# A change to a kernel

A Trainium2 kernel in Tile for eight cores. Each change is traced through the code before it is run; then its result is given, and at the end why.

## The inputs

From the reference program:

~~~python
kernel_name = 'mk_conv_seq_d2_conv_nchw256_8c8d96'
~~~

The reference program's inputs, by name, type and shape, before any split over the cores:

~~~text
x: bfloat16 [4, 256, 64, 64]
L0_conv_w1: bfloat16 [128, 256, 7, 7]
L0_conv_b1: bfloat16 [128]
L0_conv_w2: bfloat16 [49, 128, 1, 1]
L0_conv_b2: bfloat16 [49]
L1_conv_w1: bfloat16 [64, 256, 1, 1]
L1_conv_g1: bfloat16 [64]
L1_conv_b1: bfloat16 [64]
L1_conv_w2: bfloat16 [64, 64, 3, 3]
L1_conv_g2: bfloat16 [64]
L1_conv_b2: bfloat16 [64]
L1_conv_w3: bfloat16 [256, 64, 1, 1]
L1_conv_g3: bfloat16 [256]
L1_conv_b3: bfloat16 [256]
~~~

## The kernel

This version passes the check below. Parts that the changes do not touch are left out, as marked.

~~~python
from contextlib import ExitStack
import ml_dtypes
import numpy as np
from concourse import bass, mybir
from concourse.kernels.custom_comms.operand import get_peer_info
from concourse.libnrt import ArmIdentity
BF = mybir.dt.bfloat16
F32 = mybir.dt.float32
ALU = mybir.AluOpType
ACT = mybir.ActivationFunctionType
ET = mybir.EngineType
AX = mybir.AxisListType
EPS = 1e-5
PAIRS = [((1, 1), (1, 2)), ((2, 1), (2, 2)), ((1, 3), (2, 3)), ((3, 1), (3, 2)), ((3, 3),)]
NT = {1: 4, 2: 4, 3: 3}
BOTH, TOP, BOT = 0, 1, 2
PHASE = {
    (0, 0): [(0, BOTH), (1, BOTH)],
    (0, 1): [(0, BOT), (1, BOT), (2, BOTH)],
    (1, 0): [(1, BOTH), (3, BOTH)],
    (1, 1): [(1, BOT), (2, BOT), (3, BOT), (4, BOTH)],
}
def input_shard_spec():
    return {
        "x": (("core_a", "core_b"), None, None, None),
        "L0_conv_w1": (None, "hbm", None, None),
    }
def _consts():
    bf = ml_dtypes.bfloat16
    ident = np.eye(128, dtype=np.float32)
    zsel = np.zeros((128, 8, 15, 32), np.float32)
    for u in range(7):
# ... lines 33 to 43 left out
    for k in range(49):
        fold[k, BOTH, k] = fold[64 + k, BOTH, k] = 1
        fold[k, TOP, k] = 1
        fold[64 + k, BOT, k] = 1
    cb = np.concatenate([ident, mask.reshape(128, 32), fold.reshape(128, 147)], 1).astype(bf)
    f2 = np.tile(np.eye(64, dtype=np.float32), (2, 2))
    selp = np.zeros((128, 3), np.float32)
# ... lines 51 to 53 left out
    for p in range(2):
        for r in range(8):
            for slot in range(2):
# ... lines 57 to 59 left out
                sel3[p, 7 * r + 2 * t + 1 : 7 * r + 2 + 5 * t, 3 * slot + 2] = n
    cf = np.stack([np.concatenate([ident, f2, selp, sel3[p]], 1) for p in range(2)]).astype(np.float32)
    hm = np.ones((2, 128, 2), np.float32)
    hm[0, 64:, 0] = 0
    hm[1, :64, 1] = 0
    return cb, cf, zsel[:49].reshape(49, -1).astype(bf), hm
def kernel(tc, ins, outs):
# ... lines 67 to 76 left out
    half = pid % 2
    pp = es.enter_context(tc.sbuf_pool(name="persist", bufs=1))
    RN = [pp.tile([128, 3, 512 * n], BF, name=f"near{k}") for k, n in enumerate((1, 1, 2, 2, 2))]
    RF = [pp.tile([128, 4, 512], BF, name=f"far{k}") for k in range(8)]
    ev = [pp.tile([16 if i < 2 else 56, 128], F32, name=f"every{i}") for i in range(3)]
    W1 = pp.tile([128, 49, 64], BF, name="W1")
    EH = [pp.tile([128, 64], F32, name=f"eh{i}") for i in range(2)]
# ... lines 84 to 92 left out
    cb = pp.tile([128, 128 + 32 + 147], BF, name="cb")
    cf = pp.tile([128, 256 + 9], F32, name="cf")
    zs = pp.tile([49, 8, 15, 32], BF, name="zs")
    hmask = pp.tile([128, 2], F32, name="hmask_t")
    ident = cb[:, 0:128]
    mask = cb[:, 128:160].rearrange("p (a b) -> p a b", a=2)
    fold = cb[:, 160:307].rearrange("p (a b) -> p a b", a=3)
    identf, foldf, selp, sel3 = cf[:, 0:128], cf[:, 128:256], cf[:, 256:259], cf[:, 259:265]
    xT = pp.tile([128, 4, 6, 256], BF, name="xT")
    w2T = pp.tile([128, 64], BF, name="w2T")
    w2Tp = pp.tile([128, 128], BF, name="w2Tp")
    bcol = pp.tile([128, 1], F32, name="bcol")
    w1cT = pp.tile([128, 2, 64], BF, name="w1cT")
    w3T = pp.tile([128, 256], BF, name="w3T")
    dgG = pp.tile([128, 2, 128], BF, name="dgG")
    w3dz = pp.tile([128, 2, 2, 128], BF, name="w3dz")
    w3z = pp.tile([128, 2, 256], BF, name="w3z")
    WB = pp.tile([128, 2, 3, 128], BF, name="WB")
    gb = pp.tile([128, 8], F32, name="gb")
    wp = es.enter_context(tc.sbuf_pool(name="wpool", bufs=2))
    dp = es.enter_context(tc.sbuf_pool(name="dpool", bufs=1))
    ps = es.enter_context(tc.psum_pool(name="ps", bufs=1))
    psB = es.enter_context(tc.psum_pool(name="psB", bufs=3))
    wide = []
    fixed = {}
    def bank(name, dt=F32):
        if name in fixed:
            return ps.tile([128, 512], dt, name=name, tag=fixed[name])
        if wide:
            wide.append(0)
            i = len(wide) % 5
            if i < 2:
                return ps.tile([128, 512 if dt == F32 else 1024], dt, name=name, tag=f"acc{i}")
        return psB.tile([128, 512 if dt == F32 else 1024], dt, name=name, tag="b")
    acc = {}
    wz = pp.tile([128, 512], BF, name="wz")
    epst = pp.tile([128, 1], F32, name="epst")
    def warm(n):
        b = bank("warm")
        for _ in range(n):
            nc.tensor.matmul(b[:], wz[:, 0:128], wz[:], start=True, stop=True)
    early_cm = tc.sbuf_pool(name="early", bufs=1)
    ep = early_cm.__enter__()
    xr = [ep.tile([128, 48, 64], BF, name=f"xr{m}") for m in range(2)]
    ras = [
# ... lines 138 to 152 left out
    def block(slot):
        return bass.ds(128 - half * 128 if slot else half * 128, 128)
    def load_x(m):
        nc.sync.dma_start(
            out=xr[m][:, bass.ds(8 - 6 * half, 38), :],
            in_=x[0, block(m), bass.ds(half * 26, 38), :],
        )
    w1d = ins["L0_conv_w1"]
    w1t = ep.tile([128, 128, 49], BF, name="w1raw")
    def load_w1(c0, c1):
        nc.sync.dma_start(
            out=w1t[:, c0:c1].rearrange("o c t -> o (c t)"),
            in_=w1d[:, c0:c1].rearrange("o c u v -> o (c u v)"),
        )
    w2raw = ep.tile([49, 128], BF, name="w2raw")
    b1c = ep.tile([128, 1], BF, name="b1c")
    b2c = ep.tile([128, 1], BF, name="b2c")
# ... lines 170 to 180 left out
    w1c = ep.tile([64, 256], BF, name="w1c")
# ... lines 182 to 186 left out
    w2c = ep.tile([64, 64, 9], BF, name="w2c")
# ... lines 188 to 190 left out
    w3c = ep.tile([128, 2, 64], BF, name="w3c")
# ... lines 192 to 198 left out
    gbr = ep.tile([128, 8], BF, name="gbr")
    for i, nm in enumerate(("g1", "b1", "g2", "b2")):
        for h in range(2):
            nc.sync.dma_start(
                out=gbr[h * 64 : h * 64 + 64, i : i + 1],
                in_=ins["L1_conv_" + nm].rearrange("(o a) -> o a", a=1),
            )
    for i, nm in enumerate(("g3", "b3")):
        for m in range(2):
            nc.sync.dma_start(
# ... lines 209 to 211 left out
    dummy = ep.tile([128, 1], F32, name="dummy")
    nc.scalar.copy(dummy[:], epst[:])
    warm(9)
    pw = bank("pw2", BF)
    nc.tensor.transpose(pw[:, 0:49], w2raw[:, :], ident[0:49, 0:49])
    nc.vector.tensor_copy(w2T[:, 0:49], pw[:, 0:49])
    nc.vector.tensor_copy(w2Tp[:, 64:113], pw[:, 0:49])
    def make_bias():
        pb = bank("pbias")
        nc.tensor.matmul(pb[:, 0:1], w2Tp[:], b1c[:], start=True, stop=True)
        nc.vector.tensor_tensor(bcol[:], pb[:, 0:1], b2c[:], ALU.add)
    G = {}
    W = [wp.tile([128, 49, 64], BF, name="W0", bufs=1), W1]
    nc.gpsimd.memset(W[0][:, :, 49:64], 0.0)
    def fuse(groups):
        for g in groups:
            if g < 5:
                b = ps.tile([128, 512], F32, name="pfuse", tag=f"acc{g}")
            else:
                b = bank("pfuse")
            n = min(8, 49 - 8 * g)
            for t in range(n):
                nc.tensor.matmul(
                    b[:, t * 64 : t * 64 + 64], w1t[:, :, 8 * g + t], w2T[:], start=True, stop=True
                )
            dst = W[0][:, 8 * g : 8 * g + n, 0:49]
            nc.scalar.copy(dst, b[:, 0 : n * 64].rearrange("p (t k) -> p t k", k=64)[:, :, 0:49])
    def send_weights():
        for arm in tc.SwitchCoreId([ET.Pool], n=128):
            peer = by_logical[arm.logical ^ 1]
            info = get_peer_info(arm.pa, peer.pa)
            cc.remote_dma(
                W[1][:].rearrange("p t k -> p (t k)"),
                W[0][:].rearrange("p t k -> p (t k)"),
                remote_sem=sem_w,
                pid=info.peer_pid,
                routing_id=info.peer_routing_id,
                dma_engine_mask=info.peer_dma_mask,
            )
    GE = {}
    def fuse_sums(m, part):
        wv = W[m][:].rearrange("p (u v) k -> p u v k", u=7)
        add = nc.vector.tensor_tensor
        def pairsum(name, n, bufs=2):
            return wp.tile([128, n, 3, 64], BF, name=name, bufs=bufs)
        if part == -1:
            ge = pairsum("GE", 4, 1)
            GE[m] = ge
            add(ge[:, 0:4:2], wv[:, 0:7:4, 0:6:2], wv[:, 0:7:4, 1:6:2], ALU.add)
        elif part == 0:
            ge = GE[m]
            add(ge[:, 1:4:2], wv[:, 2:7:4, 0:6:2], wv[:, 2:7:4, 1:6:2], ALU.add)
            xs = wp.tile([128, 2, 7, 64], BF, name="XS")
            add(xs[:], wv[:, 0:7:4], wv[:, 2:7:4], ALU.add)
            gx = pairsum("GX", 2, 1)
            add(gx[:], xs[:, :, 0:6:2], xs[:, :, 1:6:2], ALU.add)
            G[m, 1] = [(wv[:, 0], ge[:, 0]), (wv[:, 4], ge[:, 2])], [(wv[:, 2], ge[:, 1]), (wv[:, 6], ge[:, 3])], [
                (xs[:, 0], gx[:, 0]),
                (xs[:, 1], gx[:, 1]),
            ]
        elif part == 1:
            us = wp.tile([128, 3, 7, 64], BF, name="US")
            add(us[:], wv[:, 0:6:2], wv[:, 1:6:2], ALU.add)
            gu = pairsum("GU", 3, 1)
            add(gu[:], us[:, :, 0:6:2], us[:, :, 1:6:2], ALU.add)
            lvl2(m, 2, 2, (1,))
            zs_ = wp.tile([128, 2, 7, 64], BF, name="ZS")
            add(zs_[:, 0], us[:, 0], us[:, 1], ALU.add)
            add(zs_[:, 1], us[:, 2], wv[:, 6], ALU.add)
            gz = pairsum("GZ", 2, 1)
            add(gz[:], zs_[:, :, 0:6:2], zs_[:, :, 1:6:2], ALU.add)
            G[m, 2] = [(us[:, 0], gu[:, 0]), (us[:, 2], gu[:, 2])], [(us[:, 1], gu[:, 1]), G[m, 1][1][1]], [
                (zs_[:, 0], gz[:, 0]),
                (zs_[:, 1], gz[:, 1]),
            ]
        else:
            x3 = wp.tile([128, 7, 64], BF, name="X3")
            add(x3[:], wv[:, 1], wv[:, 3], ALU.add)
            go = pairsum("GO", 3)
            add(go[:], wv[:, 1:7:2, 0:6:2], wv[:, 1:7:2, 1:6:2], ALU.add)
            g3 = pairsum("G3", 1)
            add(g3[:, 0], x3[:, 0:6:2], x3[:, 1:6:2], ALU.add)
            G[m, 3] = [(wv[:, 1], go[:, 0]), (wv[:, 5], go[:, 2])], [(wv[:, 3], go[:, 1])], [
                (x3, g3[:, 0]),
                (wv[:, 5], go[:, 2]),
            ]
    def weight(m, a, b, psi, n, mv):
        if psi >= 3:
            psi, n = ((0, 0), (1, 0), (0, 1))[n]
        row, g = G[m, a][psi][n]
        if b == 2:
            return row[:, 6] if mv == 3 else g[:, mv]
        return row[:, 2 * mv + (b == 3)]
    D = {}
    OB = {1: 6, 2: 6, 3: 5}
    def blocks(t, a):
        ob = OB[a]
        return t[:, 0 : 11 if a < 3 else 10], t[:, 0:5], t[:, 1 : ob], t[:, ob : ob + 5]
    def dtag(m, a, b):
        if 3 not in (a, b):
            return f"D{a}{b}"
        if a == 3 and b < 3:
            return f"D{1 + m}{b}"
        return f"D{min(a, 2) if b == 3 and a < 3 else a}3_{m}"
    def rows(m, a):
        xm = xr[m][:, 2:46].rearrange("p (i f) w -> p i f w", f=4)
        t = ras[m][a - 1]
        for par in range(2):
            o = par * OB[a]
            n = 5 if par or a == 3 else 6
            dst = t[:, o : o + n, :, 6:70]
            lo = slice(par, par + 2 * n - 1, 2)
            hi = slice(par + 1, par + 2 * n, 2)
            if a == 1:
                nc.vector.tensor_tensor(dst, xm[:, lo, 0:2, :], xm[:, lo, 2:4, :], ALU.subtract)
            elif a == 2:
                nc.scalar.copy(dst, xm[:, lo, 2:4, :])
            else:
                nc.vector.tensor_tensor(dst, xm[:, hi, 0:2, :], xm[:, lo, 2:4, :], ALU.subtract)
    def cols(m, a, b, eng=None):
        eng = eng or nc.vector
        d = dp.tile([128, 11, 4, 19], BF, name=f"D{a}{b}", tag=dtag(m, a, b) + ("x" if (m, a, b) == (1, 2, 1) else ""))
        n = 11 if a < 3 else 10
        src = ras[m][a - 1][:, 0:n].rearrange("p i h w -> p (i h) w").rearrange("p g (j f) -> p g f j", f=4)
        dst = d[:, 0:n].rearrange("p i (h w) j -> p (i h) w j", h=2)
        def tap(off, cnt=19):
            return src[:, :, off % 4 : off % 4 + 2, off // 4 : off // 4 + cnt]
        if b == 1:
            eng.tensor_tensor(dst, tap(0), tap(2), ALU.subtract)
        else:
            nc.gpsimd.memset(d[:, :, :, 18:19], 0.0)
            eng.tensor_tensor(dst[:, :, :, 0:18], tap(4, 18), tap(2, 18), ALU.subtract)
        D[m, a, b] = d
    def lvl2(m, a, b, which=(0, 1), eng=None):
        eng = eng or nc.vector
        src = ras[m][a - 1] if b == 2 else D[m, a, b][:]
        v = src.rearrange("p i c j -> p i (c j)")
        ob = OB[a]
        n3 = ob - 1
        w = 152 if b == 2 else 76
        for psi in which:
            n = n3 if psi else 5
            d = dp.tile([128, 5, w], BF, name=f"E{a}{b}{psi}", tag=f"E{psi}" + dtag(m, a, b))
            eng.tensor_tensor(d[:, 0:n], v[:, psi : psi + n], v[:, ob : ob + n], ALU.subtract)
            D[m, a, b, psi] = d
# ... lines 357 to 371 left out
    def make_xT(m):
        xv = xr[m].rearrange("p (r h) (w f) -> p h f r w", h=2, f=2)
        for c in range(4):
            if m == 0 and c == 3:
                b = ps.tile([128, 1024], BF, name="pxT", tag="acc2")
            else:
                b = bank("pxT", BF)
            for k in range(6):
                for q in range(4):
                    nc.tensor.transpose(
                        b[32 * q : 32 * q + 32, k * 128 : k * 128 + 128], xv[:, c // 2, c % 2, 4 * k + q, :], ident
                    )
            dst = xT[:, c, :, m * 128 : m * 128 + 128]
            src = b[:, 0:768].rearrange("p (k c) -> p k c", k=6)
            if (m and c % 2) or c == 3:
                nc.vector.tensor_copy(dst, src)
            else:
                nc.scalar.copy(dst, src)
    TAG13 = ("acc0", "acc2", "acc3", "acc0", "acc2")
    SLOT2 = (("a", 0), ("a", 1), ("b", 0), ("c", 0))
    TAG2 = {"a": "acc1", "b": "acc4", "c": "acc1"}
    acc2 = {}
    NH = {1: (2, 2, 2), 2: (2, 2, 2), 3: (2, 1, 2)}
    def accv(k, h, b, psi):
        if psi == 2:
            g, half2 = SLOT2[k]
            v = acc2[g][h * 64 : h * 64 + 64, 256 * half2 : 256 * half2 + 256]
        else:
            v = acc[k][h * 64 : h * 64 + 64, :].rearrange("p (k s x) -> p k s x", k=4, s=2)[:, :, psi % 3]
            if b == 2:
                return v.rearrange("p k (h f j) -> p k h f j", h=2, f=2)
            return v.rearrange("p k (c j) -> p k c j", c=4)
        if b == 2:
            return v.rearrange("p (g f j) -> p g f j", f=2, j=16)
        return v.rearrange("p (k c j) -> p k c j", c=4, j=16)
    started = set()
    def conv(m, k, lo=0, hi=None):
        if k not in acc:
            acc[k] = ps.tile([128, 512], F32, name=f"acc{k}", tag=TAG13[k])
            if k < 4 and SLOT2[k][0] not in acc2:
                g = SLOT2[k][0]
                acc2[g] = ps.tile([128, 512], F32, name=f"accP{k}", tag=TAG2[g])
        taps = [
            [(p, psi, n, mv) for psi in range(3) for n in range(NH[p[0]][psi]) for mv in range(NT[p[1]])]
            for p in PAIRS[k]
        ]
        if len(taps) == 2:
            seq = [(h, *t) for both in zip(*taps) for h, t in enumerate(both)]
        else:
            seq = [
                (i % 2, (3, 3), 3 + so, mu, mv)
                for i, (so, mu, mv) in enumerate((so, mu, mv) for so in range(2) for mu in range(3) for mv in range(3))
            ]
        for i, (h, (a, b), psi, n, mv) in enumerate(seq):
            if not lo <= i < (len(seq) if hi is None else hi):
                continue
            key = (h, SLOT2[k][0] if psi == 2 else k)
            dst = accv(k, h, b, psi)
            mov = moving(m, a, b, psi, n, mv)
            if b == 2 and psi != 2:
                mov = mov.rearrange("p (k h) f j -> p k h f j", h=2)
            nc.tensor.matmul(
                dst,
                weight(m, a, b, psi, n, mv),
                mov,
                start=key not in started,
                stop=m == 1,
                skip_group_check=True,
            )
            started.add(key)
    w3d = ep.tile([128, 2, 2, 64], BF, name="w3d")
    def prep():
        w2d = ep.tile([64, 9, 2, 64], BF, name="w2d")
        for h in range(2):
            nc.scalar.copy(w3d[:, :, h, :], w3c[:])
        for h in range(2):
            nc.scalar.copy(w2d[:, :, h, :], w2c[:].rearrange("o i t -> o t i"))
        pw1 = bank("pw1c", BF)
        for m in range(2):
            nc.tensor.transpose(
                pw1[:, m * 64 : m * 64 + 64], w1c[:, m * 128 : m * 128 + 128], ident[0:64, 0:64]
            )
        nc.scalar.copy(w1cT[:].rearrange("p m o -> p (m o)"), pw1[:, 0:128])
        pw2 = bank("pw2c", BF)
        for t in range(9):
            nc.tensor.transpose(
                pw2[:, t * 64 : t * 64 + 64], w2d[:, t].rearrange("o h i -> o (h i)"), ident[0:64, 0:64]
            )
        tv = pw2[:, 0:576].rearrange("p (y x o) -> p y x o", y=3, x=3)
        nc.scalar.copy(WB[0:64, 0, :, 0:64], tv[0:64, 1])
        nc.scalar.copy(WB[0:64, 0, :, 64:128], tv[0:64, 0])
        nc.scalar.copy(WB[0:64, 1, :, 64:128], tv[0:64, 2])
        nc.scalar.copy(WB[64:128, 0, :, 0:64], tv[64:128, 0])
        nc.scalar.copy(WB[64:128, 1, :, 0:64], tv[64:128, 2])
        nc.scalar.copy(WB[64:128, 1, :, 64:128], tv[64:128, 1])
    def prep3():
        pw3 = bank("pw3c", BF)
        for m in range(2):
            nc.tensor.transpose(
                pw3[:, m * 128 : m * 128 + 128], w3d[:, m].rearrange("o h c -> o (h c)"), ident
            )
        nc.scalar.copy(w3T[:], pw3[:, 0:256])
    P = {}
    def evacP(k):
        p = RN[k][:, 2, :] if k < 2 else lp.tile([128, 512], BF, name=f"P{k}")[:]
        if k == 4:
            nc.scalar.copy(p, acc[k][:])
            P[k] = p
            return
        p2 = dp.tile([128, 256], F32, name="pair2", bufs=2)
        g, half2 = SLOT2[k]
        src = acc2[g][:, 256 * half2 : 256 * half2 + 256]
        if k == 1:
            nc.scalar.activation(p2[:], src, ACT.Identity, bias=bcol[:])
        else:
            nc.scalar.copy(p2[:], src)
        nc.vector.tensor_tensor(
            p.rearrange("p (k s x) -> p k s x", k=4, s=2),
            acc[k][:].rearrange("p (k s x) -> p k s x", k=4, s=2),
            p2[:].rearrange("p (k x) -> p k x", k=4).unsqueeze(2).to_broadcast([128, 4, 2, 64]),
            ALU.add,
        )
        P[k] = p
    rows(0, 1)
    rows(0, 2)
    cols(0, 2, 1, nc.gpsimd)
    lvl2(0, 2, 2, (0,), nc.gpsimd)
    nc.gpsimd.memset(WB[:], 0.0)
    nc.gpsimd.memset(w3dz[:], 0.0)
    nc.gpsimd.memset(w3z[:], 0.0)
    cols(0, 1, 1)
    lvl2(0, 1, 1)
    lvl2(0, 1, 2)
    cols(0, 1, 3, nc.gpsimd)
    fixed["warm"] = "acc4"
    warm(3)
    make_xT(0)
    warm(4)
    fixed.clear()
    lvl2(0, 2, 1)
    fuse((0, 3, 4, 1, 5, 6, 2))
    send_weights()
    fuse_sums(0, -1)
    rows(1, 1)
    fuse_sums(0, 0)
    conv(0, 0)
    fuse_sums(0, 1)
    rows(1, 2)
    prep()
    make_bias()
    conv(0, 1)
    cols(1, 1, 1)
    cols(1, 2, 1, nc.gpsimd)
    lvl2(1, 1, 1)
    lvl2(1, 1, 2)
    lvl2(1, 2, 2, (0,), nc.gpsimd)
    cc.wait_inc(sem_w, 16, acquire=[W1[:]])
    fuse_sums(1, -1)
    fuse_sums(1, 0)
    conv(1, 0)
    prep3()
    lvl2(1, 2, 1)
    fuse_sums(1, 1)
    lvl2(0, 1, 3, (0, 1), nc.gpsimd)
    cols(0, 2, 3, nc.gpsimd)
    cols(1, 1, 3, nc.gpsimd)
    cols(1, 2, 3, nc.gpsimd)
    conv(1, 1)
    rows(0, 3)
    rows(1, 3)
    fuse_sums(0, 2)
    lvl2(0, 2, 3)
    evacP(0)
    evacP(1)
    make_xT(1)
    lvl2(1, 1, 3)
    lvl2(1, 2, 3)
    for h in range(2):
        nc.gpsimd.tensor_copy(w3dz[:, :, h, 64 * h : 64 * h + 64], w3c[:])
    nc.gpsimd.tensor_copy(gb[:], gbr[:])
    early_cm.__exit__(None, None, None)
    lp = es.enter_context(tc.sbuf_pool(name="late", bufs=1, reuse_waits="tile"))
    spare = [RF[6][:, 0:2], RF[6][:, 2:4], RF[7][:, 0:2], RF[7][:, 2:4], RN[0][:, 0:2], RN[1][:, 0:2]]
    spare = [
        t.rearrange("p a b -> p (a b)").rearrange("p (r t c w) -> p r t c w", r=2, t=4, c=4) for t in spare
    ]
    A = [spare[0:3], spare[3:6]]
    Y = lp.tile([128, 2, 32, 64], BF, name="Y")
    S = lp.tile([128, 17, 66], BF, name="S")
    AT = {}
    SM = {}
    def phaseL(fh, fw):
        L = bank("L")
        lst = PHASE[fh, fw]
        for t in range(4):
            for i, (k, f) in enumerate(lst):
                nc.tensor.matmul(
                    L[:, t * 49 : t * 49 + 49],
                    P[k][:, t * 128 : t * 128 + 128],
# ... lines 571 to 576 left out
        mx = lp.tile([128, 4], F32, name="mx", bufs=2)
        nc.vector.tensor_reduce(mx[:], Lv, axis=AX.X, op=ALU.max, negate=True)
        e = lp.tile([128, 4, 49], F32, name="e", bufs=2)
        sm = lp.tile([128, 4], F32, name="sm", bufs=2)
        for t in range(4):
            nc.scalar.activation(
                e[:, t], Lv[:, t], ACT.Exp, bias=mx[:, t : t + 1], accum_out=sm[:, t : t + 1]
            )
        SM[fh, fw] = (e, sm)
    def phaseN(fh, fw):
        e, sm = SM[fh, fw]
        nc.vector.reciprocal(sm[:], sm[:])
        at = lp.tile([128, 4, 49], BF, name="at", bufs=3)
        nc.vector.tensor_tensor(at[:], e[:], sm[:].unsqueeze(2).to_broadcast([128, 4, 49]), ALU.mult)
        AT[fh, fw] = at
    def phaseT(fh, fw):
        at = AT[fh, fw]
        pt = bank("pat", BF)
        for t in range(4):
            nc.tensor.transpose(pt[0:49, t * 128 : t * 128 + 128], at[:, t, :], ident)
        aT = lp.tile([49, 8, 4, 16], BF, name="aT", bufs=2)
        nc.scalar.copy(aT[:].rearrange("p a b c -> p (a b c)"), pt[0:49, 0:512])
        AT[fh, fw] = aT
    def phaseG(fh, fw, bs=(1, 0, 2)):
        aT = AT[fh, fw]
        for b in bs:
            rhs_ok = [rh for rh in range(2) if (2 * rh + fh, b) not in ((0, 2), (3, 0))]
            G = bank("G")
            Gv = G[:].rearrange("p (r t c j s) -> p r t c j s", r=2, t=4, c=4, j=4)
            av = aT[:].rearrange("p (t r) c (j s) -> p r t c s j", r=2, s=4)
            for rh in rhs_ok:
                r = 2 * rh + fh
                for s4 in range(4):
                    s = 2 * s4 + fw
                    ri = 4 * (b - 1) - r + 7
                    nc.tensor.matmul(
                        Gv[:, rh, :, :, :, s4],
                        zs[0:49, s, ri : ri + 4, :].rearrange("p a b -> p (a b)"),
# ... lines 615 to 621 left out
            nc.vector.tensor_tensor(
                A[fh][b][:, r0:r1].rearrange("p r t c (w f) -> p f (r t c) w", f=2)[:, fw],
                G[:, r0 * 256 : r1 * 256].rearrange("p (g w) -> p g w", w=16),
                mask[:, fw].unsqueeze(1).to_broadcast([128, n, 16]),
                ALU.mult,
            )
    def conv1(dst, hp, row, i0, n, p0, first):
        for m in range(2):
            nc.tensor.matmul(
                dst[hp * 64 : hp * 64 + 64, p0 * 64 : (p0 + n) * 64],
                w1cT[:, m, :],
                Y[:, m].rearrange("p (i f) w -> p i f w", f=4)[:, i0 : i0 + n, row, :],
                start=(m == 0 and first),
                stop=(m == 1),
                skip_group_check=True,
            )
    npy = [0]
    def involute(fh, parts=((0, 0, 0), (1, 0, 1), (0, 1, 0), (1, 1, 1))):
        for m, tp, on_act in parts:
            if True:
                b = ps.tile([128, 512], F32, name="py", tag=("acc4", "acc2", "acc3")[npy[0] % 3])
# ... lines 643 to 645 left out
                for db in (1, 0, 2):
                    for t2 in range(2):
                        t = tp * 2 + t2
                        for c in range(4):
                            rs = slice(0, 2)
                            if (fh, db) == (0, 2):
                                rs = slice(1, 2)
                            if (fh, db) == (1, 0):
                                rs = slice(0, 1)
                            nc.tensor.matmul(
                                bv[:, t2, c // 2, c % 2, rs, :],
                                xT[:, c, t + db, m * 128 : m * 128 + 128],
# ... lines 658 to 664 left out
                    :, 4 * tp : 4 * tp + 4, 128 * fh : 128 * fh + 128
                ]
                src = b[:].rearrange("p (g w) -> p g w", g=4)
                if on_act == 2:
                    nc.scalar.copy(dst[:, 0:2], src[:, 0:2])
                    nc.vector.tensor_copy(dst[:, 2:4], src[:, 2:4])
                elif not on_act:
                    nc.vector.tensor_copy(dst, src)
                else:
                    nc.scalar.copy(dst, src)
    cols(0, 3, 1, nc.gpsimd)
    cols(1, 3, 1, nc.gpsimd)
    cols(0, 3, 3, nc.gpsimd)
    cols(1, 3, 3, nc.gpsimd)
    for h in range(2):
        nc.gpsimd.tensor_copy(w3z[64 * h : 64 * h + 64, h, :], w3T[64 * h : 64 * h + 64, :])
    for m in range(2):
        nc.gpsimd.tensor_scalar(dgG[:, m], ident, gb[:, 4 + m : 5 + m], None, ALU.mult)
    nc.gpsimd.memset(S[:, :, 0:1], 0.0)
    nc.gpsimd.memset(S[:, :, 65:66], 0.0)
    conv(0, 2, 0, 24)
    phaseL(0, 0)
    lvl2(0, 3, 2)
    conv(0, 2, 24)
    phaseN(0, 0)
    lvl2(0, 3, 1)
    fuse_sums(1, 2)
    conv(1, 2)
    evacP(2)
    lvl2(1, 3, 2)
    lvl2(1, 3, 1)
    conv(0, 3, 0, 16)
    phaseT(0, 0)
# ... lines 698 to 728 left out
    involute(0, ((1, 1, 1),))
    wide.clear()
    involute(1, ((0, 0, 0), (1, 0, 1), (0, 1, 0), (1, 1, 2)))
    HX = [ps.tile([128, 512], F32, name="HX0", tag="acc0"), psB.tile([128, 512], F32, name="HX1", tag="b")]
    HZ = [ps.tile([128, 512], F32, name="HZ0", tag="acc1"), psB.tile([128, 512], F32, name="HZ1", tag="b")]
    fixed.update(warm="acc3", prow0="acc4", pg0="acc2")
    conv1(HZ[0], 0, 0, 1, 4, 0, True)
    conv1(HX[0], 1, 1, 0, 4, 0, True)
    bs0 = lp.tile([128, 4, 6], F32, name="bs0")
    conv1(HX[0], 0, 2, 0, 4, 0, True)
    conv1(HZ[0], 1, 3, 0, 4, 0, True)
    conv1(HZ[1], 0, 0, 5, 3, 0, True)
    conv1(HZ[1], 0, 0, 0, 1, 3, False)
    conv1(HX[1], 1, 1, 4, 4, 0, True)
    nc.vector.bn_stats(bs0[:, 0], HX[0][:, 0:256])
    nc.vector.bn_stats(bs0[:, 1], HZ[0][:, 0:256])
    conv1(HX[1], 0, 2, 4, 4, 0, True)
    conv1(HZ[1], 1, 3, 4, 4, 0, True)
    edge = lp.tile([128, 64], F32, name="edge")
    nc.vector.bn_stats(bs0[:, 2], HX[1][:, 0:256])
    nc.scalar.copy(edge[:], HZ[1][:, 192:256])
    nc.vector.bn_stats(bs0[:, 3], HZ[1][:, 0:256])
    ms.__exit__(None, None, None)
    pe_only = es.enter_context(ExitStack())
    pe_only.enter_context(tc.manual_schedule(engines={ET.PE, ET.DVE, ET.Activation}))
    def small(n, cols, name):
        return lp.tile([n, cols], F32, name=name)
    def stats_exchange(i, st, ncol, fold_m):
        pr = bank(f"prow{i}")
        nc.tensor.matmul(pr[0:ncol, 0:128], st[:, 0:ncol], fold_m, start=True, stop=True)
        row = small(ncol, 128, f"row{i}")
        nc.vector.tensor_copy(row[:], pr[0:ncol, 0:128])
        inc = cc.remote_dma_broadcast_einops(
            ev[i][:], row[:], remote_sem=sem_st[i], repeat="R s f -> S (R s) f"
        )
        return inc
    def bn_local(i, tiles):
        bs = lp.tile([128, len(tiles), 6], F32, name=f"bs{i}")
        for j, t in enumerate(tiles):
            nc.vector.bn_stats(bs[:, j], t)
        return bn_finish(i, bs)
    def bn_finish(i, bs):
        st = small(128, 2, f"st{i}")
        nc.vector.bn_aggr(st[:], bs[:].rearrange("p a b -> p (a b)"))
        nc.vector.scalar_tensor_tensor(st[:, 1:2], st[:, 0:1], st[:, 0:1], st[:, 1:2], ALU.mult, ALU.add)
        return st
    def bn_affine(i):
        pg = bank(f"pg{i}")
        nc.tensor.matmul(pg[:, 0:3], ev[i][:], selp[0:16, :], start=True, stop=True)
        v = small(128, 1, f"v{i}")
        sc = small(128, 1, f"sc{i}")
        bi = small(128, 1, f"bi{i}")
        nc.vector.tensor_scalar(v[:], pg[:, 1:2], pg[:, 0:1], pg[:, 2:3], ALU.mult, ALU.add)
        nc.scalar.activation(v[:], v[:], ACT.Abs_reciprocal_sqrt, bias=epst[:])
        nmg = small(128, 1, f"nmg{i}")
        nc.vector.tensor_tensor(nmg[:], pg[:, 1:2], gb[:, 2 * i : 2 * i + 1], ALU.mult)
        nc.vector.scalar_tensor_tensor(bi[:], nmg[:], v[:], gb[:, 2 * i + 1 : 2 * i + 2], ALU.mult, ALU.add)
        nc.vector.tensor_tensor(sc[:], v[:], gb[:, 2 * i : 2 * i + 1], ALU.mult)
        return sc, bi
    for arm in tc.SwitchCoreId([ET.Pool], n=128):
        peer = by_logical[arm.logical ^ 1]
        info = get_peer_info(arm.pa, peer.pa)
        for n in range(2):
            hp = slice(64 * n, 64 * n + 64)
            cc.remote_dma(
                EH[1 - n][hp],
                edge[hp],
                remote_sem=sem_halo,
                pid=info.peer_pid,
                routing_id=info.peer_routing_id,
                dma_engine_mask=info.peer_dma_mask,
            )
    for n in range(2):
        hp = slice(64 * n, 64 * n + 64)
        nc.gpsimd.tensor_copy(EH[n][hp], edge[hp])
    st = bn_finish(0, bs0)
    warm(6)
    inc0 = stats_exchange(0, st, 2, foldf)
    warm(5)
    cc.wait_inc(sem_st[0], inc0, acquire=[ev[0][:]])
    cc.wait_inc(sem_halo, 32, acquire=[e[:] for e in EH])
    sc, bi = bn_affine(0)
    warm(4)
    xv = [t[:, 0:256].rearrange("p (i w) -> p i w", i=4) for t in HX]
    zv = [t[:, 0:256].rearrange("p (i w) -> p i w", i=4) for t in HZ]
    def act_aff(dst, src):
        nc.scalar.activation(dst, src, ACT.Relu, bias=bi[:], scale=sc[:])
    zg = [(S[:, 2:5:2, 1:65], zv[0][:, 0:2]), (S[:, 6:9:2, 1:65], zv[0][:, 2:4]), (S[:, 10:15:2, 1:65], zv[1][:, 0:3])]
    def aff(g):
        nc.vector.tensor_scalar(*zg[g], sc[:], bi[:], ALU.mult, ALU.add)
    def clip(g):
        nc.vector.tensor_scalar(zg[g][0], zg[g][0], 0.0, None, ALU.max)
    def edge_row(n, eng, step):
        row = S[:, 16 * n, 1:65]
        if step == 0:
            eng.tensor_scalar(row, EH[n][:], sc[:], bi[:], ALU.mult, ALU.add)
        else:
            eng.tensor_scalar(row, row, 0.0, hmask[:, n : n + 1], ALU.max, ALU.mult)
    edge_row(1, nc.gpsimd, 0)
    edge_row(1, nc.gpsimd, 1)
    aff(0)
    edge_row(0, nc.vector, 0)
    clip(0)
    edge_row(0, nc.vector, 1)
    aff(1)
    clip(1)
    act_aff(S[:, 1:4:2, 1:65], xv[0][:, 0:2])
    act_aff(S[:, 5:8:2, 1:65], xv[0][:, 2:4])
    act_aff(S[:, 9:16:2, 1:65], xv[1])
    act_aff(*zg[2])
    fixed.clear()
    c2t = [ps.tile([128, 512], F32, name=f"C2_{n}", tag=f"acc{2 + n}") for n in range(3)]
    for n in range(4):
        c2 = c2t[0][:, 256 * n : 256 * n + 256] if n < 2 else c2t[n - 1][:, 0:256]
        for i in range(6):
            bl, dx = i // 3, i % 3
            nc.tensor.matmul(
                c2,
                WB[:, bl, dx, :],
                S[:, 4 * n + bl : 4 * n + bl + 4, dx : dx + 64],
                start=(i == 0),
                stop=(i == 5),
            )
    C2 = [c2t[0][:], c2t[1][:, 0:256], c2t[2][:, 0:256]]
    warm(4)
    bs1 = lp.tile([128, 3, 6], F32, name="bs1")
    for j, t in enumerate(C2):
        nc.vector.bn_stats(bs1[:, j], t)
    st = small(128, 2, "st1")
    nc.vector.bn_aggr(st[:], bs1[:].rearrange("p a b -> p (a b)"))
    nc.vector.scalar_tensor_tensor(st[:, 1:2], st[:, 0:1], st[:, 0:1], st[:, 1:2], ALU.mult, ALU.add)
    inc1 = stats_exchange(1, st, 2, foldf)
    warm(5)
    cc.wait_inc(sem_st[1], inc1, acquire=[ev[1][:]])
    sc, bi = bn_affine(1)
    warm(6)
    hs = small(128, 4, "hs")
    h2 = [lp.tile([128, 512 if q == 0 else 256], BF, name=f"H2_{q}") for q in range(3)]
    tmp = [lp.tile([128, 256], BF, name=f"h2tmp{q}") for q in range(2)]
    for q in range(2):
        c = slice(256 * q, 256 * q + 256)
        nc.scalar.activation(
            h2[0][:, c], C2[0][:, c], ACT.Relu, bias=bi[:], scale=sc[:], accum_out=hs[:, q : q + 1]
        )
    for q in range(2):
        nc.vector.tensor_scalar(tmp[q][:], C2[q + 1], sc[:], bi[:], ALU.mult, ALU.add)
    for q in range(2):
        nc.vector.tensor_scalar(h2[q + 1][:], tmp[q][:], 0.0, 0.0, ALU.max, ALU.add, accum_out=hs[:, q + 2 : q + 3])
    H2 = [h2[0][:, 0:256], h2[0][:, 256:512], h2[1][:], h2[2][:]]
    cnt = [0]
    slots = [("acc1", ps), ("acc0", ps), ("b", psB), ("b", psB), ("b", psB), ("acc2", ps), ("acc3", ps), ("acc4", ps)]
    def conv3(m, q, tag=None):
        tg, pool = slots[cnt[0] % 8]
        cnt[0] += 1
        t = pool.tile([128, 512], F32, name="c3", tag=tg)
        for par in range(2):
            nc.tensor.matmul(
                t[:].rearrange("p (j r w) -> p r j w", r=2, w=64)[:, par],
                w3z[:, par, m * 128 : m * 128 + 128],
                H2[q],
                start=(par == 0),
                stop=True,
                skip_group_check=True,
            )
        return t
    bs3 = lp.tile([128, 4, 6], F32, name="bs3")
    st3 = small(128, 7, "st3")
    hsb = lp.tile([128, 2, 4], BF, name="hsb")
    nc.gpsimd.tensor_copy(hsb[:, 0], hs[:])
    nc.gpsimd.tensor_tensor(hsb[:, 1], hs[:], hsb[:, 0], ALU.subtract)
    for n, q in enumerate(range(4)):
        t = conv3(0, q)
        nc.vector.bn_stats(bs3[:, q], t[:])
        t = conv3(1, q)
        junk = lp.tile([128, 512], BF, name="junk", bufs=2)
        nc.scalar.activation(junk[:], t[:], ACT.Square, accum_out=st3[:, 3 + q : 4 + q])
    pm = bank("pm")
    for i in range(8):
        nc.tensor.matmul(
            pm[:, 0:1], w3T[:, 128:256], hsb[:, i // 4, i % 4 : i % 4 + 1], start=(i == 0), stop=(i == 7)
        )
    warm(2)
    nc.scalar.copy(st3[:, 2:3], pm[:, 0:1])
    nc.vector.bn_aggr(st3[:, 0:2], bs3[:].rearrange("p a b -> p (a b)"))
    nc.vector.scalar_tensor_tensor(
        st3[:, 1:2], st3[:, 0:1], st3[:, 0:1], st3[:, 1:2], ALU.mult, ALU.add
    )
    FT = {}
    def preload(k):
        m, q = k // 4, k % 4
        FT[k] = (
            ps.tile([128, 512], F32, name=f"FT{k}", tag=f"acc{k}")
            if k < 5
            else psB.tile([128, 512], F32, name=f"FT{k}", tag="b")
        )
        nc.tensor.matmul(
            FT[k][:],
            ident,
            Y[:, m, 8 * q : 8 * q + 8, :].rearrange("p h w -> p (h w)"),
            start=True,
            stop=False,
            skip_group_check=True,
        )
    pe_only.close()
    fs = es.enter_context(ExitStack())
    fs.enter_context(tc.manual_schedule(engines={ET.PE, ET.DVE, ET.Activation}))
    def c3mm(k, lhs=None, first=False):
        lhs = w3s[k // 4][:] if lhs is None else lhs
        for par in range(2):
            nc.tensor.matmul(
                FT[k][:].rearrange("p (j r w) -> p r j w", r=2, w=64)[:, par],
                lhs[:, par],
                H2[k % 4],
                start=(first and par == 0),
                stop=True,
                skip_group_check=True,
            )
    FT[0] = ps.tile([128, 512], F32, name="FT0", tag="acc0")
    c3mm(0, w3z[:, :, 0:128], True)
    preload(1)
    inc2 = stats_exchange(2, st3, 7, identf)
    for k in range(2, 5):
        preload(k)
    warm(1)
    cc.wait_inc(sem_st[2], inc2, acquire=[ev[2][:]])
    pg = bank("pg3")
    nc.tensor.matmul(pg[:, 0:6], ev[2][:], sel3[0:56, :], start=True, stop=True)
    warm(4)
    sc3 = small(128, 2, "sc3")
    bi3 = small(128, 2, "bi3")
    v3 = small(128, 2, "v3")
    dg = lp.tile([128, 2, 128], BF, name="dg")
    w3s = [lp.tile([128, 2, 128], BF, name=f"w3s{m}") for m in range(2)]
    NG = [(0, 1), (1, 1), (2, 2), (4, 2), (6, 2)]
    FG = [lp.tile([128, 512 * n], BF, name=f"F{k}") for k, n in NG]
    F = [FG[0], FG[1]] + [FG[2 + i // 2][:, 512 * (i % 2) : 512 * (i % 2) + 512] for i in range(6)]
    pw3s = bank("pw3s")
    def w3scale_a(m):
        for par in range(2):
            nc.tensor.matmul(
                pw3s[:, par * 128 : par * 128 + 128],
                w3dz[:, m, par],
                dg[:, m],
                start=True,
                stop=True,
                skip_group_check=True,
            )
    def w3scale_b(m):
        nc.scalar.copy(w3s[m][:].rearrange("p a b -> p (a b)"), pw3s[:, 0:256])
    def make_sc(m):
        c = slice(m, m + 1)
        nc.vector.tensor_tensor(sc3[:, c], v3[:, c], gb[:, 4 + m : 5 + m], ALU.mult)
    def make_bi(m):
        c = slice(m, m + 1)
        nc.vector.scalar_tensor_tensor(bi3[:, c], nmg3[:, c], v3[:, c], gb[:, 6 + m : 7 + m], ALU.mult, ALU.add)
    def relu(k, on_act):
        m = k // 4
        if on_act:
            nc.scalar.activation(F[k][:], FT[k][:], ACT.Relu, bias=bi3[:, m : m + 1])
        else:
            nc.vector.tensor_scalar(F[k][:], FT[k][:], bi3[:, m : m + 1], 0.0, ALU.add, ALU.max)
    def make_v(m):
        g = [pg[:, 3 * m + i : 3 * m + i + 1] for i in range(3)]
        nc.vector.tensor_scalar(v3[:, m : m + 1], g[1], g[0], g[2], ALU.mult, ALU.add)
    def make_rs(m):
        nc.scalar.activation(v3[:, m : m + 1], v3[:, m : m + 1], ACT.Abs_reciprocal_sqrt, bias=epst[:])
    ftmp = lp.tile([128, 256], F32, name="ftmp")
    nmg3 = small(128, 2, "nmg3")
    def make_nmg(m):
        nc.vector.tensor_tensor(nmg3[:, m : m + 1], pg[:, 3 * m + 1 : 3 * m + 2], gb[:, 4 + m : 5 + m], ALU.mult)
    make_v(0)
    make_rs(0)
# ... lines 1001 to 1004 left out
    def f0(h):
        c = slice(256 * h, 256 * h + 256)
        nc.vector.scalar_tensor_tensor(
            ftmp[:], FT[0][:, c], sc3[:, 0:1], Y[:, 0, 4 * h : 4 * h + 4, :].rearrange("p h w -> p (h w)"), ALU.mult, ALU.add
        )
        nc.vector.tensor_scalar(F[0][:, c], ftmp[:], bi3[:, 0:1], 0.0, ALU.add, ALU.max)
    nc.scalar.activation(dg[:, 0], dgG[:, 0], ACT.Identity, scale=v3[:, 0:1])
    f0(0)
    w3scale_a(0)
    make_rs(1)
    nc.vector.tensor_scalar(dg[:, 1], dgG[:, 1], v3[:, 1:2], None, ALU.mult)
    w3scale_b(0)
    f0(1)
# ... lines 1018 to 1039 left out
    NEAR, FAR = (1, 5, 4), (2, 6, 3, 7)
    parts = [[(0, 256), (256, 512)]] + [[(0, 512)]] * 7
    def dst(r, k, n, b=1):
        m, q = k // 4, k % 4
        c = (m + r) % 2
        h = 32 * (r % 2) + 8 * q
        o = out[r // 2 : r // 2 + 2 * b - 1 : 2, 128 * c : 128 * c + 128, h : h + 8 * n, :]
        return o.rearrange("b c h w -> c b (h w)")
    for arm in tc.SwitchCoreId([ET.Pool, ET.SP], n=128):
        r = arm.logical % 8
        if r == 0:
            def engines(ranks):
                return sum(
                    bin(get_peer_info(by_logical[arm.logical + i].pa, arm.pa).peer_dma_mask).count("1")
                    for i in ranks
                )
            def near(g):
                k, n = NG[g]
                cc.wait_inc(sem_n[g], engines(NEAR) * sum(len(parts[i]) for i in range(k, k + n)), acquire=[RN[g][:]])
                nc.sync.dma_start(out=dst(1, k, n, 2), in_=RN[g][:, 0:2, :])
                nc.sync.dma_start(out=dst(4, k, n), in_=RN[g][:, 2:3, :])
            def far(k):
                cc.wait_inc(sem_f[k], engines(FAR) * len(parts[k]), acquire=[RF[k][:]])
                nc.sync.dma_start(out=dst(2, k, 1, 2), in_=RF[k][:, 0:2, :])
                nc.sync.dma_start(out=dst(3, k, 1, 2), in_=RF[k][:, 2:4, :])
# ... lines 1065 to 1076 left out
        else:
            peer = by_logical[arm.logical - r]
            info = get_peer_info(arm.pa, peer.pa)
            for k in range(8):
                if r in NEAR:
                    g = max(i for i in range(5) if NG[i][0] <= k)
                    o = 512 * (k - NG[g][0])
                    to, sem = RN[g][:, NEAR.index(r), o : o + 512], sem_n[g]
# ... lines 1085 to 1097 left out
~~~

## The check

Each version is built for the chip and then run in the instruction-level simulator with its race detector on. The run must end, and the outputs must be finite and agree with the reference within bounds. A version can fail by a data race, a semaphore race, a deadlock, NaN or inf, wrong values, a read of memory that it has not written, or a refusal by the build. The simulator fills memory that was never written with NaN and refuses most reads of bytes that still belong to an earlier tile. Tile gives a tile its slot at its first write; tiles of one tag take their slots in the order in which the code first writes them, while other ready work may be reordered; a deadlock over slots is found when the kernel is built. The race detector takes semaphore waits and drains, with what follows from them, as order. Queue order serves between TensorE's matmuls and transposes, except in the row-tile case below; on another engine it does not order a compute instruction's write after an earlier compute instruction's read, whatever the distance. It also counts as data races, when nothing orders them, two engines on one PSUM bank and 32-partition quadrant, reads included; two matmuls from different row tiles of one tiling mode into one bank and quadrant; and two Pool instructions in which different Q7 cores both read or both write the same 16 partitions, the cores being counted from each operand's start partition. A wait on an engine's compute instruction covers its earlier compute instructions. Most reads of SBUF or PSUM bytes last written under another tensor's name are refused, padding included.

## Change 1, to the kernel above

~~~diff
--- before.py
+++ after.py
@@ -439,9 +439,9 @@
                 skip_group_check=True,
             )
             started.add(key)
-    w3d = ep.tile([128, 2, 2, 64], BF, name="w3d")
+    w3d = pp.tile([128, 2, 2, 64], BF, name="w3d")
+    w2d = pp.tile([64, 9, 2, 64], BF, name="w2d")
     def prep():
-        w2d = ep.tile([64, 9, 2, 64], BF, name="w2d")
         for h in range(2):
             nc.scalar.copy(w3d[:, :, h, :], w3c[:])
         for h in range(2):
@@ -452,10 +452,15 @@
                 pw1[:, m * 64 : m * 64 + 64], w1c[:, m * 128 : m * 128 + 128], ident[0:64, 0:64]
             )
         nc.scalar.copy(w1cT[:].rearrange("p m o -> p (m o)"), pw1[:, 0:128])
-        pw2 = bank("pw2c", BF)
+    def prep2():
+        pw2 = ps.tile([128, 1024], BF, name="pw2c", tag="acc2")
         for t in range(9):
             nc.tensor.transpose(
                 pw2[:, t * 64 : t * 64 + 64], w2d[:, t].rearrange("o h i -> o (h i)"), ident[0:64, 0:64]
+            )
+        for m in range(2):
+            nc.tensor.transpose(
+                pw2[:, 576 + m * 128 : 704 + m * 128], w3d[:, m].rearrange("o h c -> o (h c)"), ident
             )
         tv = pw2[:, 0:576].rearrange("p (y x o) -> p y x o", y=3, x=3)
         nc.scalar.copy(WB[0:64, 0, :, 0:64], tv[0:64, 1])
@@ -464,13 +469,7 @@
         nc.scalar.copy(WB[64:128, 0, :, 0:64], tv[64:128, 0])
         nc.scalar.copy(WB[64:128, 1, :, 0:64], tv[64:128, 2])
         nc.scalar.copy(WB[64:128, 1, :, 64:128], tv[64:128, 1])
-    def prep3():
-        pw3 = bank("pw3c", BF)
-        for m in range(2):
-            nc.tensor.transpose(
-                pw3[:, m * 128 : m * 128 + 128], w3d[:, m].rearrange("o h c -> o (h c)"), ident
-            )
-        nc.scalar.copy(w3T[:], pw3[:, 0:256])
+        nc.scalar.copy(w3T[:], pw2[:, 576:832])
     P = {}
     def evacP(k):
         p = RN[k][:, 2, :] if k < 2 else lp.tile([128, 512], BF, name=f"P{k}")[:]
@@ -496,13 +495,9 @@
     rows(0, 2)
     cols(0, 2, 1, nc.gpsimd)
     lvl2(0, 2, 2, (0,), nc.gpsimd)
-    nc.gpsimd.memset(WB[:], 0.0)
-    nc.gpsimd.memset(w3dz[:], 0.0)
-    nc.gpsimd.memset(w3z[:], 0.0)
     cols(0, 1, 1)
     lvl2(0, 1, 1)
     lvl2(0, 1, 2)
-    cols(0, 1, 3, nc.gpsimd)
     fixed["warm"] = "acc4"
     warm(3)
     make_xT(0)
@@ -521,15 +516,15 @@
     make_bias()
     conv(0, 1)
     cols(1, 1, 1)
+    lvl2(1, 1, 2, (0, 1), nc.gpsimd)
     cols(1, 2, 1, nc.gpsimd)
     lvl2(1, 1, 1)
-    lvl2(1, 1, 2)
     lvl2(1, 2, 2, (0,), nc.gpsimd)
+    cols(0, 1, 3, nc.gpsimd)
     cc.wait_inc(sem_w, 16, acquire=[W1[:]])
     fuse_sums(1, -1)
     fuse_sums(1, 0)
     conv(1, 0)
-    prep3()
     lvl2(1, 2, 1)
     fuse_sums(1, 1)
     lvl2(0, 1, 3, (0, 1), nc.gpsimd)
@@ -546,6 +541,9 @@
     make_xT(1)
     lvl2(1, 1, 3)
     lvl2(1, 2, 3)
+    nc.gpsimd.memset(WB[:], 0.0)
+    nc.gpsimd.memset(w3dz[:], 0.0)
+    nc.gpsimd.memset(w3z[:], 0.0)
     for h in range(2):
         nc.gpsimd.tensor_copy(w3dz[:, :, h, 64 * h : 64 * h + 64], w3c[:])
     nc.gpsimd.tensor_copy(gb[:], gbr[:])
@@ -676,8 +674,6 @@
     cols(1, 3, 1, nc.gpsimd)
     cols(0, 3, 3, nc.gpsimd)
     cols(1, 3, 3, nc.gpsimd)
-    for h in range(2):
-        nc.gpsimd.tensor_copy(w3z[64 * h : 64 * h + 64, h, :], w3T[64 * h : 64 * h + 64, :])
     for m in range(2):
         nc.gpsimd.tensor_scalar(dgG[:, m], ident, gb[:, 4 + m : 5 + m], None, ALU.mult)
     nc.gpsimd.memset(S[:, :, 0:1], 0.0)
@@ -747,6 +743,7 @@
     edge = lp.tile([128, 64], F32, name="edge")
     nc.vector.bn_stats(bs0[:, 2], HX[1][:, 0:256])
     nc.scalar.copy(edge[:], HZ[1][:, 192:256])
+    prep2()
     nc.vector.bn_stats(bs0[:, 3], HZ[1][:, 0:256])
     ms.__exit__(None, None, None)
     pe_only = es.enter_context(ExitStack())
@@ -802,9 +799,11 @@
         hp = slice(64 * n, 64 * n + 64)
         nc.gpsimd.tensor_copy(EH[n][hp], edge[hp])
     st = bn_finish(0, bs0)
-    warm(6)
+    warm(4)
     inc0 = stats_exchange(0, st, 2, foldf)
     warm(5)
+    for h in range(2):
+        nc.gpsimd.tensor_copy(w3z[64 * h : 64 * h + 64, h, :], w3T[64 * h : 64 * h + 64, :])
     cc.wait_inc(sem_st[0], inc0, acquire=[ev[0][:]])
     cc.wait_inc(sem_halo, 32, acquire=[e[:] for e in EH])
     sc, bi = bn_affine(0)
@@ -813,7 +812,7 @@
     zv = [t[:, 0:256].rearrange("p (i w) -> p i w", i=4) for t in HZ]
     def act_aff(dst, src):
         nc.scalar.activation(dst, src, ACT.Relu, bias=bi[:], scale=sc[:])
-    zg = [(S[:, 2:5:2, 1:65], zv[0][:, 0:2]), (S[:, 6:9:2, 1:65], zv[0][:, 2:4]), (S[:, 10:15:2, 1:65], zv[1][:, 0:3])]
+    zg = [(S[:, 4:9:2, 1:65], zv[0][:, 1:4]), (S[:, 2:3, 1:65], zv[0][:, 0:1]), (S[:, 10:15:2, 1:65], zv[1][:, 0:3])]
     def aff(g):
         nc.vector.tensor_scalar(*zg[g], sc[:], bi[:], ALU.mult, ALU.add)
     def clip(g):
@@ -829,31 +828,31 @@
     aff(0)
     edge_row(0, nc.vector, 0)
     clip(0)
+    aff(1)
     edge_row(0, nc.vector, 1)
-    aff(1)
     clip(1)
-    act_aff(S[:, 1:4:2, 1:65], xv[0][:, 0:2])
     act_aff(S[:, 5:8:2, 1:65], xv[0][:, 2:4])
     act_aff(S[:, 9:16:2, 1:65], xv[1])
     act_aff(*zg[2])
+    act_aff(S[:, 1:4:2, 1:65], xv[0][:, 0:2])
     fixed.clear()
-    c2t = [ps.tile([128, 512], F32, name=f"C2_{n}", tag=f"acc{2 + n}") for n in range(3)]
-    for n in range(4):
-        c2 = c2t[0][:, 256 * n : 256 * n + 256] if n < 2 else c2t[n - 1][:, 0:256]
+    C2 = {}
+    for n in (1, 2, 3, 0):
+        c2 = ps.tile([128, 512], F32, name=f"C2_{n}", tag=f"acc{(0, 2, 3, 4)[n]}")
+        C2[n] = c2[:, 0:256]
         for i in range(6):
             bl, dx = i // 3, i % 3
             nc.tensor.matmul(
-                c2,
+                C2[n],
                 WB[:, bl, dx, :],
                 S[:, 4 * n + bl : 4 * n + bl + 4, dx : dx + 64],
                 start=(i == 0),
                 stop=(i == 5),
             )
-    C2 = [c2t[0][:], c2t[1][:, 0:256], c2t[2][:, 0:256]]
     warm(4)
-    bs1 = lp.tile([128, 3, 6], F32, name="bs1")
-    for j, t in enumerate(C2):
-        nc.vector.bn_stats(bs1[:, j], t)
+    bs1 = lp.tile([128, 4, 6], F32, name="bs1")
+    for j in (1, 2, 3, 0):
+        nc.vector.bn_stats(bs1[:, j], C2[j])
     st = small(128, 2, "st1")
     nc.vector.bn_aggr(st[:], bs1[:].rearrange("p a b -> p (a b)"))
     nc.vector.scalar_tensor_tensor(st[:, 1:2], st[:, 0:1], st[:, 0:1], st[:, 1:2], ALU.mult, ALU.add)
@@ -863,20 +862,16 @@
     sc, bi = bn_affine(1)
     warm(6)
     hs = small(128, 4, "hs")
-    h2 = [lp.tile([128, 512 if q == 0 else 256], BF, name=f"H2_{q}") for q in range(3)]
-    tmp = [lp.tile([128, 256], BF, name=f"h2tmp{q}") for q in range(2)]
-    for q in range(2):
-        c = slice(256 * q, 256 * q + 256)
-        nc.scalar.activation(
-            h2[0][:, c], C2[0][:, c], ACT.Relu, bias=bi[:], scale=sc[:], accum_out=hs[:, q : q + 1]
-        )
-    for q in range(2):
-        nc.vector.tensor_scalar(tmp[q][:], C2[q + 1], sc[:], bi[:], ALU.mult, ALU.add)
-    for q in range(2):
-        nc.vector.tensor_scalar(h2[q + 1][:], tmp[q][:], 0.0, 0.0, ALU.max, ALU.add, accum_out=hs[:, q + 2 : q + 3])
-    H2 = [h2[0][:, 0:256], h2[0][:, 256:512], h2[1][:], h2[2][:]]
+    H2 = [lp.tile([128, 256], BF, name=f"H2_{q}") for q in range(4)]
+    tmp = {q: lp.tile([128, 256], BF, name=f"h2tmp{q}") for q in (3, 0)}
+    for q in (1, 2):
+        nc.scalar.activation(H2[q][:], C2[q], ACT.Relu, bias=bi[:], scale=sc[:], accum_out=hs[:, q : q + 1])
+    for q in (3, 0):
+        nc.vector.tensor_scalar(tmp[q][:], C2[q], sc[:], bi[:], ALU.mult, ALU.add)
+    for q in (3, 0):
+        nc.vector.tensor_scalar(H2[q][:], tmp[q][:], 0.0, 0.0, ALU.max, ALU.add, accum_out=hs[:, q : q + 1])
     cnt = [0]
-    slots = [("acc1", ps), ("acc0", ps), ("b", psB), ("b", psB), ("b", psB), ("acc2", ps), ("acc3", ps), ("acc4", ps)]
+    slots = [("acc1", ps), ("b", psB), ("b", psB), ("b", psB), ("acc2", ps), ("acc3", ps), ("acc4", ps), ("acc0", ps)]
     def conv3(m, q, tag=None):
         tg, pool = slots[cnt[0] % 8]
         cnt[0] += 1
@@ -885,7 +880,7 @@
             nc.tensor.matmul(
                 t[:].rearrange("p (j r w) -> p r j w", r=2, w=64)[:, par],
                 w3z[:, par, m * 128 : m * 128 + 128],
-                H2[q],
+                H2[q][:],
                 start=(par == 0),
                 stop=True,
                 skip_group_check=True,
@@ -896,7 +891,7 @@
     hsb = lp.tile([128, 2, 4], BF, name="hsb")
     nc.gpsimd.tensor_copy(hsb[:, 0], hs[:])
     nc.gpsimd.tensor_tensor(hsb[:, 1], hs[:], hsb[:, 0], ALU.subtract)
-    for n, q in enumerate(range(4)):
+    for n, q in enumerate((1, 2, 3, 0)):
         t = conv3(0, q)
         nc.vector.bn_stats(bs3[:, q], t[:])
         t = conv3(1, q)
@@ -938,7 +933,7 @@
             nc.tensor.matmul(
                 FT[k][:].rearrange("p (j r w) -> p r j w", r=2, w=64)[:, par],
                 lhs[:, par],
-                H2[k % 4],
+                H2[k % 4][:],
                 start=(first and par == 0),
                 stop=True,
                 skip_group_check=True,
~~~

### Trace

1. The hunks, in order.
- `w3d` and `w2d` move from pool `ep` to `pp`.
- `prep` loses its second half. `prep2` holds the nine `w2d` transposes, two `w3d` transposes, the WB copies and the w3T copy, in one PSUM tile of tag `acc2`. `prep3` goes.
- The memsets of WB, w3dz and w3z move from the first Pool work to just before the w3dz copies.
- `cols(0, 1, 3, nc.gpsimd)` moves to just before the `sem_w` wait. `lvl2(1, 1, 2)` moves to Pool.
- The w3T to w3z copies move behind `stats_exchange(0)`. `prep2()` is called after the `edge` copy. `warm(6)` becomes `warm(4)`.
- `zg` is regrouped, and `aff`, `edge_row` and `act_aff` are reordered.
- C2 becomes four tiles on acc0, acc2, acc3 and acc4. bs1 becomes `[128, 4, 6]`, H2 four tiles, tmp a dict; the `slots` list rotates and the conv3 order becomes 1, 2, 3, 0.

2. Lifetime of the moved tiles. Does `prep2` read anything in `ep`, which is closed by then? It reads `w2d`, `w3d` and `ident`. All three are in `pp`, the first two written by `nc.scalar.copy` in `prep` from `w3c` and `w2c` while `ep` is open. `w3d[:, :, h, :]` for h = 0, 1 covers all 256 columns; `w2d[:, :, h, :]` covers 9 x 2 x 64 on 64 partitions. The transposes therefore read only written bytes. The last `w3c` reader, the w3dz copy, stays before `early_cm.__exit__`.

3. Space. `w3d` takes 512 B and `w2d` 2304 B per partition, 2816 B in all. While `ep` is open the sum is unchanged, since the same bytes left `ep`. In the late phase it grows by 2816 B (H2: 2048 B before and after; tmp the same). The printed early tiles come to about 12 KiB for xr, 12 KiB for w1raw and several KiB more, besides `ras`; the printed late tiles (Y 8 KiB, FG 8 KiB, S, softmax and small tiles) come to some 35 KiB. The late phase looks like the peak, with `ras` unseen. This leaves a small doubt, not a finding.

4. The `pw2c` tile. It is `[128, 1024]` BF, 2048 B, one bank. Transposes write columns 0 to 575, then m = 0 at 576:704 and m = 1 at 704:832; the copy reads 576:832, 256 columns into `w3T[:]`. Input and output are both bf16, runs even. The Trainium skill's PSUM page says that a 2-byte transpose clears the bank's bits and overwrites, so sharing the bank destroys no data as nothing accumulates there. Row tiles: the nine transposes have K = 64 at partition 0, the two have K = 128. The 64-row ones share one tile, and the full-array ones are another tiling mode, so no pair is two row tiles of one mode.

5. Tag `acc2`. Does `pw2c` block or get blocked? Before it come the `py` tiles of `involute`, each evacuated by ACT or DVE in lines already traced. HX and HZ sit on acc0, acc1 and two `b` slots. After it `pg0` takes acc2 through `fixed`, first written in `bn_affine(0)`, and needs the ACT copies to WB and w3T. Those copies wait only for the transposes and for the Pool memset of WB, which is issued long before. No edge runs back from `pg0`, so there is no cycle.

6. Memsets against later writers. WB: Pool memset, then ACT copies; two engines, so Tile makes a wait. The same six blocks as before are filled. w3dz: memset and then copies, both over 128 partitions from start 0, so the cores match.

7. w3z on Pool. The memset starts at partition 0, so cores 4 to 7 write partitions 64 to 127; the h = 1 copy starts at 64, so by the check's counting cores 0 to 3 write those bytes. Is there an order between them? The copy waits for ACT's w3T copy, which follows the PE transposes. On PE these follow `conv1`, whose Y comes through A, P and the convs. `conv(0, 2)`'s pair (1, 3), (2, 3) precedes the memset on Pool, but `conv(0, 3)` and `conv(1, 3)` use `cols(0, 3, 1)` and `cols(1, 3, 1)`, Pool instructions traced after the memset. A wait on these covers the memset. Even apart from that, ACT's WB copies wait for the WB memset, though that one precedes w3z's. The chain through `conv(., 3)` closes it if Pool keeps the traced order. The h = 0 and h = 1 copies touch different partitions.

8. Readers of w3z and w3T. With w3T written only in `prep2`, an earlier reader would read memory that has not been written. The printed readers are the w3z copies, `pm`, conv3 and `c3mm(0, ...)`, all after. Lines 698 to 728 are left out and cannot be checked for w3T or WB.

9. `cols(0, 1, 3)` later. Its tag is `D13_0`, its source `ras[0][0]`. First printed reader: `lvl2(0, 1, 3, ...)`, traced after. `rows(0, 3)`, which writes `ras[0][2]`, is also traced after. `rows(1, 1)` now precedes it, writing `ras[1][0]`; the `ras` definition is left out, and the separate indices indicate separate tiles.

10. `lvl2(1, 1, 2, (0, 1), nc.gpsimd)`. Operands are bf16 in SBUF, which Pool may use. The source is `ras[1][0]` from `rows(1, 1)`. Its tags `E0D12` and `E1D12` are shared with m = 0, so the write waits for `conv(0, 0)`. Does `conv(0, 0)` need any Pool work traced behind it? Its inputs are (0, 1, 1) and (0, 1, 2) from DVE, and weights from `fuse_sums(0, 0)` and `fuse_sums(0, 1)` on DVE; none comes from later Pool work. `cols(1, 2, 1, gpsimd)` has its own tag `D21x`. `conv(1, 0)` comes after. `send_weights` is traced on Pool ahead of all this, so the peer's `sem_w` of 16 is not held up.

11. Affine rows. Old: rows 2, 4 from zv0[0:2] and rows 6, 8 from zv0[2:4]. New: rows 4, 6, 8 from zv0[1:4] and row 2 from zv0[0:1]. Row 2 + 2i takes index i in both. Each `aff(g)` precedes its `clip(g)`. Rows 1, 3, 5, 7, 9 to 15 and 10, 12, 14 come from ACT, and 0 and 16 from `edge_row`; all 17 are written before the matmuls. DVE reads acc1 while ACT reads acc0 and the `b` banks, so the engines stay apart.

12. C2 banks. n = 1 goes to acc2 (after `pg0`), 2 to acc3 (after warm tiles), 3 to acc4 (after `prow0`), 0 to acc0 (after HX[0]). HX[0]'s last reader is `act_aff(S[:, 1:4:2, ...], xv[0][:, 0:2])`, traced before C2_0, and it also feeds C2_0's rows 0 to 4. n = 3 reads up to row 16. Each group has its own bank with `start=(i == 0)`.

13. Statistics and H2. Four bn_stats of 256 fill bs1 columns 0 to 3 before `bn_aggr`. H2[1] and H2[2] are written by ACT from acc2 and acc3, H2[3] and H2[0] by DVE from acc4 and acc0; hs columns q = 0 to 3 are all written before `hsb`.

14. conv3 slots. Tiles 0 to 7: acc1 (HZ[0], read out), b, b, b, acc2, acc3, acc4, acc0. The last four follow readers of C2_1, C2_2, C2_3 and C2_0, all traced earlier. Tile 7 on acc0 is released by the `Square` activation; FT0 then takes acc0 on PE. `pm` takes a `b` slot whose reader precedes. Every wait points backward. `cnt` reaches 8 exactly. `H2[q][:]` has 256 columns against 4 x 64 outputs.

15. Weighing. The riskiest new access is the w3T/WB path through `pw2c` on acc2 after `ep` is closed; `w2d = pp.tile(...)` and `w3d = pp.tile(...)`, filled in `prep`, close it. Remaining doubt is late-phase space, the left-out lines 698 to 728 and `ras`. No fault stands, so the forecast is a pass.

Verdict before the run: it passes the check (chance of passing: 85 in 100).

### Result

The version passed the check.

## Why change 1 passed

A near version deadlocked:

~~~text
concourse.bass_interp.DeadlockException: Deadlock detected!
Tile warm_2052 (needed by I-2053, InstMatmult from kernel.py::133) is waiting for a slot of tag 'acc3' of pool 'ps' (bufs=1); all of that tag's slots are held by C2_2_2031.
If the tiles on a line above must be live at the same time, raise bufs= for their tag or give some of them another tag.
Core 0, ins I-2054, InstMatmult from kernel.py::133 deadlocked waiting for instruction I-2053, InstMatmult from kernel.py::133 to start in instruction I-2054
Core 0, ins I-2055, InstMatmult from kernel.py::133 deadlocked waiting for instruction I-2054, InstMatmult from kernel.py::133 to start in instruction I-2055
[cut]
~~~

From that version to this one:

~~~diff
--- before.py
+++ after.py
@@ -836,4 +836,5 @@
     act_aff(*zg[2])
     act_aff(S[:, 1:4:2, 1:65], xv[0][:, 0:2])
+    fixed.clear()
     C2 = {}
     for n in (1, 2, 3, 0):
~~~

The place that could most easily break is the `warm(4)` that follows the four C2 matmul groups. `bank("warm")` takes its tag from `fixed`, and `fixed.update(warm="acc3", prow0="acc4", pg0="acc2")` set it to `acc3` earlier. The loop now puts C2_2 on `acc3`, and C2_2 must live on until the H2 activation, which needs `bn_affine(1)`. The `fixed.clear()` before `C2 = {}` sends that `warm(4)` to tag `b` of `psB`.

The near version lacks only that line, and its message names the result: a `warm` tile wants tag `acc3` of pool `ps` (bufs=1), held by C2_2. The circle, read from the code, is likely this: PE is under `manual_schedule`, so the warm matmuls come before those of `stats_exchange(1, ...)` and `bn_affine(1)`. Those two produce `sc` and `bi` for C2_2's last reader, so the slot cannot come free.

With the line present, the tag `b` slots need at most the release of HX[1] or HZ[1], whose readers are traced earlier. The rule comes from the message and the statement of the check: tiles of one tag wait for its slots, and this tag has one. In the near version no program is built, so nothing reaches a chip.

The trace in hindsight. Steps 12 and 14 carried the pass by following PSUM tags to earlier readers. Neither tested the `warm(4)` after the C2 groups or the `fixed.clear()` that moves it off `acc3`, so the tightest point was left unexamined.

Step 10 is false in "weights from `fuse_sums(0, 0)` and `fuse_sums(0, 1)`". Both taps of `conv(0, 0)` have a = 1, so its weights are `G[0, 1]`, set in part 0 from part -1's GE; `fuse_sums(0, 1)` sets `G[0, 2]` and is traced after it. The conclusion there stands.

The result settles the space doubt of step 3 and, for this build, the unseen lines in steps 8 and 9, which rested on left-out code.

To carry over. When long-lived PSUM tiles are given new tags of one slot, check every later helper tile, warm-up matmuls included, against the tag map in force at that point. Under a manual schedule, ask whether the holder's last reader needs work queued behind the helper.
